# A change to a kernel

A Trainium2 kernel in raw Bass. Each change is traced through the code before it is run; then its result is given, and at the end why.

## The inputs

The reference program's inputs, by name, type and shape:

~~~text
x: float32 [64, 128, 128]
ctx_512: float32 [64, 120, 64]
L0_xattn_Wq: float32 [128, 128]
L0_xattn_Wkv: float32 [256, 64]
L0_xattn_Wo: float32 [128, 128]
L0_ffn_Wr: float32 [8, 128]
L0_ffn_br: float32 [8]
L0_ffn_W1: float32 [8, 512, 128]
L0_ffn_b1: float32 [8, 512]
L0_ffn_W2: float32 [8, 128, 512]
L0_ffn_b2: float32 [8, 128]
L1_xattn_ln1_g: float32 [128]
L1_xattn_ln1_b: float32 [128]
L1_xattn_ln2_g: float32 [128]
L1_xattn_ln2_b: float32 [128]
L1_xattn_a1_wq: float32 [16, 128, 32]
L1_xattn_a1_wk: float32 [16, 128, 32]
L1_xattn_a1_wv: float32 [16, 128, 32]
L1_xattn_a1_li1_w: float32 [512, 128]
L1_xattn_a1_li1_b: float32 [128]
L1_xattn_a1_lnx_g: float32 [128]
L1_xattn_a1_lnx_b: float32 [128]
L1_xattn_a1_lny_g: float32 [128]
L1_xattn_a1_lny_b: float32 [128]
L1_xattn_a1_ln3_g: float32 [128]
L1_xattn_a1_ln3_b: float32 [128]
L1_xattn_a1_li2_w: float32 [128, 512]
L1_xattn_a1_li2_b: float32 [512]
L1_xattn_a1_li3_w: float32 [512, 128]
L1_xattn_a1_li3_b: float32 [128]
L1_xattn_a2_wq: float32 [16, 128, 32]
L1_xattn_a2_wk: float32 [16, 64, 32]
L1_xattn_a2_wv: float32 [16, 64, 32]
L1_xattn_a2_li1_w: float32 [512, 128]
L1_xattn_a2_li1_b: float32 [128]
L1_xattn_a2_lnx_g: float32 [128]
L1_xattn_a2_lnx_b: float32 [128]
L1_xattn_a2_lny_g: float32 [64]
L1_xattn_a2_lny_b: float32 [64]
L1_xattn_a2_ln3_g: float32 [128]
L1_xattn_a2_ln3_b: float32 [128]
L1_xattn_a2_li2_w: float32 [128, 512]
L1_xattn_a2_li2_b: float32 [512]
L1_xattn_a2_li3_w: float32 [512, 128]
L1_xattn_a2_li3_b: float32 [128]
L1_ffn_router_w: float32 [128, 64]
L1_ffn_w1: float32 [64, 128, 128]
L1_ffn_w2: float32 [64, 64, 128]
~~~

## The kernel

This version passes the check below. Parts that the changes do not touch are left out, as marked.

~~~python
import concourse.bass as bass
from concourse import mybir
from contextlib import ExitStack
F32 = mybir.dt.float32
BF16 = mybir.dt.bfloat16
I32 = mybir.dt.int32
U32 = mybir.dt.uint32
ALU = mybir.AluOpType
ACT = mybir.ActivationFunctionType
AX = mybir.AxisListType
P = 128
TOK = 128
CTX = 120
LAT = 64
HEADS = 16
NG = 4
D0 = 8
D1 = 32
E0, FF0 = 8, 512
E1, TOPK, CAP, I1 = 64, 4, 128, 64
EPS = 1e-5
def positive(n):
    return not isinstance(n, int) or n > 0
class Unit:
    def __init__(self, base, i, per, r):
        self.base, self.i, self.per, self.r = base, i, per, r
# ... lines 27 to 30 left out
def build_program(nc, t, out, NB=64):
    NTOK = NB * TOK
    TILES0 = NB + E0
    PAD0 = NTOK
    SLOTS0 = E0 * NTOK + TILES0 * P
    SLOTS1 = E1 * CAP
    CROWS = TOPK * NTOK
# ... lines 38 to 41 left out
    list1_d = nc.dram_tensor("list1_d", (SLOTS1, 2), F32).ap()
    c_d = nc.dram_tensor("c_d", (CROWS, P), F32).ap()
    y127_d = nc.dram_tensor("y127_d", (E1, P), F32).ap()
    ctx = ExitStack()
    with ctx:
        def sb(name, shape, dt=F32):
            return ctx.enter_context(nc.sbuf_tensor(name, shape, dt))
        def sem(name):
            return ctx.enter_context(nc.semaphore(name))
        xres = sb("xres", [P, NB, P])
# ... lines 52 to 57 left out
        w1_1 = big[:, 0:8192].rearrange("p (e f) -> p e f", e=E1)
        w2_1 = big[:, 8192:12288].rearrange("p (e h) -> p e h", e=E1 // 2)
# ... lines 60 to 73 stand in the diff
        ltri = sb("ltri", [P, P], BF16)
        onesb = sb("onesb", [P, P], BF16)
        zeros = sb("zeros", [P, P])
        wqT0 = sb("wqT0", [P, P])
        wkvT0 = sb("wkvT0", [LAT, 2 * P])
        woT0 = sb("woT0", [P, P])
        wrT0 = sb("wrT0", [P, E0])
        br0 = sb("br0", [P, E0])
        rw1 = sb("rw1", [P, E1])
        wq, wk, wv, li1, li2, li3, bv = ([sb(f"{n}{a}", [P, 512]) for a in (1, 2)]
                                         for n in ("wq", "wk", "wv", "li1", "li2", "li3", "bv"))
        bq, bk, b2c = ([sb(f"{n}{a}", [P, 4]) for a in (1, 2)] for n in ("bq", "bk", "b2c"))
        li1b, li3b, g_ln, b_ln = ([sb(f"{n}{a}", [P, P]) for a in (1, 2)]
                                  for n in ("li1b", "li3b", "g_ln", "b_ln"))
        cols = sb("cols", [P, 2, 6])
        qT = sb("qT", [P, 2, 512])
        kT = sb("kT", [P, 512])
        kbd = sb("kbd", [P, NG, 512])
        vS = sb("vS", [P, 2, 512])
        nmax = sb("nmax", [P, 2, 4])
        prob = sb("prob", [P, 2, 512])
        pT = sb("pT", [P, 2, 512])
        pTm = sb("pTm", [P, 2, 512])
        den = sb("den", [P, 2, HEADS])
        rd = sb("rd", [P, HEADS])
        rdx = sb("rdx", [P, 512])
        rS = sb("rS", [P, 512])
        oT = sb("oT", [P, 2, 512])
        zS = sb("zS", [P, P])
        zT = sb("zT", [P, P])
# ... lines 104 to 107 left out
        xx = sb("xx", [P, P])
        shared = sb("shared", [P, 1024])
        xxb = shared[:, 0:512].rearrange("p (u d) -> p u d", d=P)
        hT = shared[:, 512:1024]
# ... lines 112 to 119 stand in the diff
        xnS = sb("xnS", [P, 2, P])
        xnT = sb("xnT", [P, P])
        st_h, st_x, st_c, st_3, st_n = (sb(n, [P, 10]) for n in
                                        ("st_h", "st_x", "st_c", "st_3", "st_n"))
        lg = sb("lg", [P, E1])
# ... lines 125 to 137 left out
        count1 = sb("count1", [P, E1])
        pos = sb("pos", [P, E1])
# ... lines 140 to 142 left out
        dest = sb("dest", [P, 2, 4], U32)
        pay = sb("pay", [P, 2, TOPK, 2])
# ... lines 145 to 160 left out
        nt_f = sb("nt_f", [1, E0])
        ends = sb("ends", [1, E0])
# ... lines 163 to 168 stand in the diff
        cb = [vS[:, 0, :], vS[:, 1, :], oT[:, 0, :], oT[:, 1, :]]
        poS = pT[:, 0, :].rearrange("p (b d) -> p b d", d=P)
        poT = pT[:, 1, :].rearrange("p (b d) -> p b d", d=P)
        csum2 = prob
# ... lines 173 to 179 stand in the diff
        s_const = sem("s_const")
        s_load0 = sem("s_load0")
# ... lines 182 to 184 left out
        s_made = sem("s_made")
        s_init = sem("s_init")
        s_c0 = sem("s_c0")
        s_prep = sem("s_prep")
        s_prep_pe = sem("s_prep_pe")
        s_q, s_k, s_v = sem("s_q"), sem("s_k"), sem("s_v")
        s_kd = [sem(f"s_kd{g}") for g in range(NG)]
# ... lines 192 to 195 left out
        s_pt = [sem("s_pt_even"), sem("s_pt_odd")]
        s_ptm = sem("s_ptm")
        s_pv = sem("s_pv")
        s_rd = sem("s_rd")
# ... lines 200 to 205 stand in the diff
        s_z, s_c = sem("s_z"), sem("s_c")
        s_ht = sem("s_ht")
        s_zT = sem("s_zT")
        s_qps, s_kps, s_vps = sem("s_qps"), sem("s_kps"), sem("s_vps")
# ... lines 210 to 213 left out
        s_xo = sem("s_xo")
        s_3var, s_3rstd = sem("s_3var"), sem("s_3rstd")
        s_z3, s_z3t, s_z3T = sem("s_z3"), sem("s_z3t"), sem("s_z3T")
        s_li2, s_gelu, s_li3 = sem("s_li2"), sem("s_gelu"), sem("s_li3")
        s_ss = sem("s_ss")
        s_sum = sem("s_sum")
        s_nvar, s_nrstd = sem("s_nvar"), sem("s_nrstd")
        s_xn, s_xnt, s_xnT = sem("s_xn"), sem("s_xnt"), sem("s_xnT")
        s_lgps = sem("s_lgps")
        s_lg = sem("s_lg")
        s_v8 = sem("s_v8")
# ... lines 225 to 228 left out
        s_cumr = sem("s_cumr")
        s_dest = sem("s_dest")
        s_xnd = [sem("s_xnd_even"), sem("s_xnd_odd")]
        s_sc = [sem("s_sc_even"), sem("s_sc_odd")]
        s_sc1 = [sem("s_sc1_even"), sem("s_sc1_odd")]
# ... lines 234 to 254 left out
        NINIT = -(-(SLOTS0 // P) // P) + 2
# ... lines 256 to 263 left out
            def n(self, each, k=0):
                return self.i * (self.per * each) + ((self.base + self.off) * each + k)
            def l(self, each, k=0):
                return self.i * (self.per * each) + (self.off * each + k)
            def b(self, each, k=0):
                return self.i * (2 * each) + (self.first * each + k)
            def gb(self, each, k=0):
                return self.i * (2 * each) + ((self.base + self.first) * each + k)
            def pair(self, each):
                return self.i * each + self.first // 2 * each
# ... lines 274 to 286 left out
        def pipeline_b(eng, half):
# ... lines 288 to 291 left out
            def fixed(p):
                def at(d):
                    q = p + d
                    if 2 <= q < 2 * NB - 2:
                        return seq(0, q + 2)
                    ends = {-2: (0, 0, 0), 0: (1, 1, 0), 2 * NB - 1: (2 * NB - 2, NB - 2, 1),
                            2 * NB + 1: (2 * NB - 1, NB - 1, 1)}
                    return Work(0, 4, *ends[q], NB) if q in ends else None
                return at
            for p in range(-6, 10):
                half(fixed(p))
# ... lines 303 to 309 stand in the diff
            for i in range(2):
# ... lines 311 to 325 left out
        def _(sp):
            x_v = t["x"].rearrange("b s d -> s b d")
# ... lines 328 to 333 stand in the diff
                              (rw1, "router")):
                sp.dma_start(dst[:, :], t[name]).then_inc(s_load0, 16)
            sp.dma_start(br0[:, :], t["br0"].partition_broadcast(P)).then_inc(s_load0, 16)
            def load_rest():
                sp.dma_start(xres[:, FIRST:NB, :], x_v[:, FIRST:NB, :]).then_inc(s_x[1], 16)
                sp.dma_start(ctx_sb[:, FIRST:NB, :], c_v[:, FIRST:NB, :]).then_inc(s_x[1], 16)
            def load_layer1():
                for a in range(2):
                    for n, dst in (("wq", wq), ("wk", wk), ("wv", wv), ("li1", li1), ("li2", li2),
                                   ("li3", li3), ("b2c", b2c)):
                        rows = LAT if (a == 1 and n in ("wk", "wv")) else P
                        sp.dma_start(dst[a][0:rows, :], t[f"{n}{a}"]).then_inc(s_load, 16)
                    for n, dst in (("li1b", li1b), ("li3b", li3b), ("g_ln", g_ln), ("b_ln", b_ln)):
                        sp.dma_start(dst[a][:, :], t[f"{n}{a}"].partition_broadcast(P)).then_inc(s_load, 16)
                    for k, n in enumerate(("lnxg", "lnxb", "lnyg", "lnyb", "ln3g", "ln3b")):
# ... lines 349 to 355 stand in the diff
                for at in range(0, rows, P):
                    n = min(P, rows - at)
                    sp.dma_start(list0_rows[at:at + n, :], padlist0[0:n, :]).then_inc(s_init, 16)
                list1_v = list1_d.rearrange("(p e) c -> p (e c)", e=E1)
                sp.dma_start(list1_v, padlist1[:, :].bitcast(F32)).then_inc(s_init, 16)
                sp.dma_start(xn0_d[NTOK:NTOK + P, :], zeros[:, :]).then_inc(s_init, 16)
# ... lines 362 to 411 left out
            def half_b(at):
                y, t3 = at(4), at(-3)
                if y and y.a == 0:
                    if positive(n := y.b(1, -1)):
                        sp.wait_ge(s_x2, n)
# ... lines 417 to 424 stand in the diff
            for s in range(2):
                sp.wait_ge(s_sc1[s], 64 * (NB // 2))
# ... lines 427 to 465 left out
        def _(pe):
# ... lines 467 to 483 left out
            def scores_ahead(u, h, g):
                if g < 2 and u:
                    scores(u, g + 2)
                if g >= 2 and h:
                    scores(h, g - 2)
            def transposes(u, g):
                T = u.T
                pe.wait_ge(s_exp, u.n(4, g + 1))
                if positive(n := u.n(2, g // 2)):
                    pe.wait_ge(s_pt[g % 2], n)
                for c in range(4):
                    last = tr(tbank[g % 2][0:T, c * P:(c + 1) * P],
                              prob[:, g % 2, c * T:(c + 1) * T], ident)
                last.then_inc(s_tr, 1)
# ... lines 498 to 519 left out
            def spread(u):
                pe.wait_ge(s_rd, u.n(1, 1))
                if positive(n := u.n(1, 0)):
                    pe.wait_ge(s_rs, n)
                for g in range(1 if u.base == 0 else 4):
                    w = slice(g * P, (g + 1) * P)
                    last = tr(dbank[:, w], rdx[:, w], ident)
                last.then_inc(s_r, 1)
            def router_transpose(v, b):
                pe.wait_ge(s_xn, v.gb(1, 1))
                tr(b[:, 0:P], xnS[:, v.bs, :], ident).then_inc(s_xnt, 1)
            def router_logits(v, b, w, n):
                pe.wait_ge(s_xnT, v.gb(1, 1))
                mm(b[:, 0:n], xnT[:, :], w[:, :], start=True, stop=True).then_inc(s_lgps, 1)
            def router_counts(v, b, n):
                pe.wait_ge(s_mask, v.gb(1, 1))
# ... lines 536 to 542 stand in the diff
                if h.base == 0:
                    pe.wait_ge(s_c, h.n(1, 1))
                elif h.a:
                    pe.wait_ge(s_c, h.gb(1, 1))
# ... lines 547 to 666 left out
            def project(h, b, w, x, T, done):
                for c in range(4):
# ... lines 669 to 751 stand in the diff
                pe.wait_ge(s_h, u.count(1, 1))
                pe.wait_ge(s_hT, u.count(1, -1))
                pe.nop(nofuse=True)
                tr(bank[4 + q][:, 0:P], glu[:, q, :], ident).then_inc(s_htr, 1)
# ... lines 756 to 804 left out
        def _(act):
# ... lines 806 to 816 left out
            def exps_ahead(u, h, g):
                if g < 2 and u:
                    exps(u, g + 2)
                if g >= 2 and h:
                    exps(h, g - 2)
            def pt_even(u, g):
                act.wait_ge(s_tr, u.n(4, g + 1))
                if positive(n := u.n(4, g - 1)):
                    act.wait_ge(s_pv, n)
                af(pT[0:u.T, 0, :], tbank[0][0:u.T, :], ACT.Copy).then_inc(s_pt[0], 1)
            def copy_spread(t, width):
                act.wait_ge(s_r, t.n(1, 1))
                if positive(n := t.n(1, 0)):
                    act.wait_ge(s_oT, n)
                af(rS[:, 0:width], dbank[:, 0:width], ACT.Copy).then_inc(s_rs, 1)
            def inputs_T(h):
                act.wait_ge(s_ht, h.n(1, 1))
                if h.base == 0 or h.a:
                    af(cT[:, :], m0[0:LAT, P:P + CTX], ACT.Copy)
                af(zT[:, :], m0[:, 0:P], ACT.Copy).then_inc(s_zT, 1)
            def copy_xnT(v, b):
                act.wait_ge(s_xnt, v.gb(1, 1))
                af(xnT[:, :], b[:, 0:P], ACT.Copy).then_inc(s_xnT, 1)
# ... lines 840 to 862 left out
            def relu(u, q):
                act.wait_ge(s_htr, u.count(1, 1))
                if positive(n := u.count(1, -1)):
                    act.wait_ge(s_yps, n)
# ... lines 867 to 908 stand in the diff
                act.wait_ge(s_h, u.count(1, -1))
                af(silu[:, q, 0:I1], bank[2 + q][:, 0:I1], ACT.Silu).then_inc(s_sil, 1)
            def last_slot(u, k, q):
                act.wait_ge(s_y, u.count(1, 1))
                af(ylast[96:128, k, :], bank[6 + q][96:128, 0:P], ACT.Copy).then_inc(s_yl, 1)
# ... lines 914 to 942 left out
        def _(pool):
            g_ = nc.gpsimd
            def rstd(st, rows=P, a=1.0, c=EPS):
                g_.tensor_scalar(st[0:rows, 8:9], st[0:rows, 7:8], a, c, ALU.mult, ALU.add)
                pool.drain()
                return g_.tensor_tensor(st[0:rows, 9:10], st[0:rows, 8:9], neghalf[0:rows, :], ALU.pow)
# ... lines 949 to 955 stand in the diff
                    pool.wait_ge(s_hvar, h2.n(1, 1))
                    pool.nop(nofuse=True)
                    rstd(st_h).then_inc(s_hrstd, 1)
                if t:
                    pool.wait_ge(s_nvar, t.n(1, 1))
# ... lines 961 to 980 left out
            def scatter(u, k, dst, idx):
                pool.wait_ge(s_y, u.count(1, 1))
                pool.nop(nofuse=True)
                g_.indirect_dma_start(out=dst, out_offset=bass.IndirectOffsetOnAxis(
                    ap=idx[:, k:k + 1].bitcast(U32), axis=0), in_=yS[:, k, :], in_offset=None,
                    bounds_check=dst.shape[0] - 1, oob_is_err=False)\
                    .then_inc(s_ysc[k], 16)
            def experts(n, base, src, dst, idx, ready):
# ... lines 989 to 994 left out
                def after(last):
                    for k in range(RING - LAG, RING):
                        scatter(Unit(base, last, RING, k), k, dst, idx)
# ... lines 998 to 1018 stand in the diff
                    if h2.a:
# ... lines 1020 to 1022 left out
                    if h2.a:
# ... lines 1024 to 1046 stand in the diff
                    rstd(st_x)
                    pool.drain()
                    pool.wait_ge(s_ht, h2.n(1, 0))
                    pool.nop(nofuse=True)
                    normalise(zS[:, :], xx[:, :], st_x).then_inc(s_z, 1)
                    if positive(n := h2.l(1, -3)):
                        pool.wait_ge(s_xo, n)
# ... lines 1054 to 1074 stand in the diff
            pool.wait_ge(s_c0, 16 * (CROWS // (4 * P)))
            def indices_there(u, k):
# ... lines 1077 to 1094 left out
        def _(dve):
            v_ = nc.vector
            def after():
                dve.drain()
            def copy(o, i):
                return v_.tensor_copy(o, i)
            def norm_stats(st, src, done, rows=P):
                v_.bn_stats(st[0:rows, 0:6], src)
                after()
                v_.bn_aggr(st[0:rows, 6:8], st[0:rows, 0:6]).then_inc(done, 1)
            def normalise(dst, src, st, rows=P):
                return v_.tensor_scalar(dst, src, st[0:rows, 6:7], st[0:rows, 9:10],
                                        ALU.subtract, ALU.mult)
# ... lines 1108 to 1115 left out
            def maxima_ahead(u, h, g):
                if g < 2 and u:
                    maxima(u, g + 2)
                if g >= 2 and h:
                    maxima(h, g - 2)
            def pt_odd(u, g):
                dve.wait_ge(s_tr, u.n(4, g + 1))
                if positive(n := u.n(4, g - 1)):
                    dve.wait_ge(s_pv, n)
                copy(pT[0:u.T, 1, :], tbank[1][0:u.T, :]).then_inc(s_pt[1], 1)
# ... lines 1126 to 1139 left out
            def finish_core(u, width):
                dve.wait_ge(s_rs, u.n(1, 1))
                dve.wait_ge(s_pv, u.n(4, 4))
                v_.tensor_tensor(oT[:, u.slot, 0:width], obank[:, 0:width], rS[:, 0:width],
                                 ALU.mult).then_inc(s_oT, 1)
            def bcast(col, n):
                return col.unsqueeze(2).to_broadcast([P, 4, n])
            v_.memset(zeros[:, :], 0.0).then_inc(s_made, 1)
            v_.memset(onesb[:, :], 1.0)
            v_.memset(count0[:, :], 0.0)
# ... lines 1150 to 1157 stand in the diff
            v_.tensor_scalar(wqT0[:, :], wqT0[:, :], float(D0) ** -0.5, None, ALU.mult)\
                .then_inc(s_made, 1)
# ... lines 1160 to 1262 left out
            v_.tensor_scalar(stile[:, :], etile[:, :], float(NTOK), None, ALU.mult)
            after()
# ... lines 1265 to 1270 stand in the diff
                if a:
                    after()
                copy(tmp[0:rk, :], cols[0:rk, a, 3:4].to_broadcast([rk, P])).then_inc(s_prep, 1)
# ... lines 1274 to 1340 left out
            def second_norm(h):
# ... lines 1342 to 1350 left out
                after()
                norm_stats(st_x, xx[:, :], s_xvar)
# ... lines 1353 to 1372 stand in the diff
                dve.nop(nofuse=True)
                v_.max(out=v8[:, :], in_=lg[:, :])
                after()
                v_.tensor_scalar(nv0[:, :], v8[:, 0:1], -1.0, None, ALU.mult).then_inc(s_v8, 1)
# ... lines 1377 to 1382 left out
                after()
                v_.tensor_reduce(mask_f[:, :], oh4[:, :, :].rearrange("p k e -> p e k"), AX.X, ALU.add)
# ... lines 1385 to 1402 stand in the diff
                v_.tensor_tensor(oh4s[:, :, :], oh4[:, :, :],
                                 posw[:, :].unsqueeze(1).to_broadcast([P, TOPK, E1]), ALU.mult)
# ... lines 1405 to 1408 left out
                v_.tensor_scalar(pay_i[:, s, :, 0], pay_i[:, s, :, 0], 2.0 * P, None, ALU.add)
# ... lines 1410 to 1458 stand in the diff
                    if positive(n := t.l(1, 0)):
                        dve.wait_ge(s_ss, n)
                    v_.tensor_tensor(xo[:, :], m0[:, 0:P], xxb[:, t.ring, :], ALU.add)\
# ... lines 1462 to 1478 stand in the diff
            after()
# ... lines 1480 to 1537 left out
                step_c(0, k)
# ... lines 1539 to 1560 stand in the diff
    for s in range(2):
# ... lines 1562 to 1565 left out
def layouts(np, a):
    c = np.ascontiguousarray
# ... lines 1568 to 1573 stand in the diff
    o["wrT0"] = c(a["L0_ffn_Wr"].T)
# ... lines 1575 to 1605 left out
    NB = a["x"].shape[0]
# ... lines 1607 to 1613 left out
~~~

## The check

Each version is built for the chip and then run in the instruction-level simulator with its race detector on. The run must end, and the outputs must be finite and agree with the reference within bounds. A version can fail by a data race, a semaphore race, a deadlock, NaN or inf, wrong values, a read of memory that it has not written, or a refusal by the build. The simulator fills memory that was never written with NaN and refuses most reads of bytes that still belong to an earlier tile. The race detector takes semaphore waits and drains, with what follows from them, as order. Queue order serves between TensorE's matmuls and transposes, except in the row-tile case below; on another engine it does not order a compute instruction's write after an earlier compute instruction's read, whatever the distance. It also counts as data races, when nothing orders them, two engines on one PSUM bank and 32-partition quadrant, reads included; two matmuls from different row tiles of one tiling mode into one bank and quadrant; and two Pool instructions in which different Q7 cores both read or both write the same 16 partitions, the cores being counted from each operand's start partition. A wait on an engine's compute instruction covers its earlier compute instructions. Most reads of SBUF or PSUM bytes last written under another tensor's name are refused, padding included.

## Change 1, to the kernel above

~~~diff
--- before.py
+++ after.py
@@ -60,14 +60,13 @@
         cst = sb("cst", [P, CST_WIDTH])
         cst_i = sb("cst_i", [P, CSTI_WIDTH], I32)
         ident = cst[:, 0:128]
-        ltri_f = cst[:, 128:256]
-        ones_h = cst[:, 256:384].rearrange("p (g c) -> p g c", g=NG)
-        ones32 = cst[:, 384:416]
-        iota64 = cst[:, 416:480]
-        slot0 = cst[:, 480:488]
-        kmask = cst[:, 488:492]
-        neghalf = cst[:, 493:494]
-        tilenum = cst[0:1, 494:494 + TILES0]
+        ones32 = cst[:, 128:160]
+        iota64 = cst[:, 160:224]
+        slot0 = cst[:, 224:232]
+        kmask = cst[:, 232:236]
+        neghalf = cst[:, 236:237]
+        tilenum = cst[0:1, 238:238 + TILES0]
+        pick = cst[:, 318:830].rearrange("p (c t) -> p c t", c=4)
         padlist0 = cst_i[:, 0:128]
         padlist1 = cst_i[:, 128:256]
         tokid = cst_i[:, 256:258]
@@ -112,8 +111,8 @@
         b2bc0 = shared[:, :].rearrange("p (e d) -> p e d", e=E0)
         xo = sb("xo", [P, P])
         ss = sb("ss", [P, P])
-        ssa = sb("ssa", [P, P])
-        ssb = sb("ssb", [P, P])
+        ssa = woT0
+        ssb = zeros
         xp = sb("xp", [P, 2, P])
         z3 = sb("z3", [P, P])
         z3T = sb("z3T", [P, P])
@@ -163,6 +162,12 @@
         etile, stile, btile = (rS[0:1, at:at + TILES0] for at in (0, P, 2 * P))
         etile_i = sb("etile_i", [1, TILES0], I32)
         base_i = sb("base_i", [1, TILES0], I32)
+        kT2 = pTm
+        pTb = kbd
+        pTmb = (prob, pT)
+        nm = padlist0.bitcast(F32)
+        nmT = padlist1.bitcast(F32)
+        lnden = rdx
         list1 = kbd[:, 0, 0:2 * (E1 + 4)].rearrange("p (e c) -> p e c", c=2)
         list1_i = list1.bitcast(I32)
         y127 = kbd[0:E1, 1, 0:P]
@@ -173,7 +178,9 @@
         acc = pTm[:, 0, :].rearrange("p (b d) -> p b d", d=P)
         acc2 = pTm[:, 1, :].rearrange("p (b d) -> p b d", d=P)
         outS = kT[:, :].rearrange("p (b d) -> p b d", d=P)
-        bank = [ctx.enter_context(nc.psum_tensor(f"bank{i}", [P, 512], F32)) for i in range(8)]
+        core = ctx.enter_context(nc.psum_tensor("core", [P, 4, 512], F32))
+        bank = [core[:, i, :] for i in range(4)]
+        bank += [ctx.enter_context(nc.psum_tensor(f"bank{i}", [P, 512], F32)) for i in range(4, 8)]
         sbank, tbank = bank[0:2], bank[2:4]
         obank, dbank = bank[4], bank[5]
         m0, m1 = bank[6], bank[7]
@@ -200,6 +207,10 @@
         s_r = sem("s_r")
         s_rs = sem("s_rs")
         s_oT = sem("s_oT")
+        s_score, s_nm, s_nmt, s_nmT = sem("s_score"), sem("s_nm"), sem("s_nmt"), sem("s_nmT")
+        s_scoreT, s_pexp, s_pmask = sem("s_scoreT"), sem("s_pexp"), sem("s_pmask")
+        s_den, s_ln, s_rden = sem("s_den"), sem("s_ln"), sem("s_rden")
+        s_val, s_oTb = sem("s_val"), sem("s_oTb")
         s_hvar, s_hrstd = sem("s_hvar"), sem("s_hrstd")
         s_xvar, s_xrstd = sem("s_xvar"), sem("s_xrstd")
         s_cvar, s_crstd = sem("s_cvar"), sem("s_crstd")
@@ -303,7 +314,7 @@
             with eng.Fori(3, NPAIR - 1) as i:
                 for r in range(4):
                     half(lambda d: seq(i, r + d))
-            for p in range(2 * NB - 6, 2 * NB + 7):
+            for p in range(2 * NB - 6, 2 * NB + 8):
                 half(fixed(p))
         def ring_rounds(eng, n, step, after):
             rounds = n // RING
@@ -328,6 +339,7 @@
             c_v = t["ctx"].rearrange("b s d -> s b d")
             sp.dma_start(cst[:, :], t["cst"]).then_inc(s_const, 16)
             sp.dma_start(cst_i[:, :], t["cst_i"]).then_inc(s_const, 16)
+            sp.dma_start(xx[:, :], t["ltri"]).then_inc(s_const, 16)
             sp.dma_start(xres[:, 0:FIRST, :], x_v[:, 0:FIRST, :]).then_inc(s_x[0], 16)
             sp.dma_start(ctx_sb[:, 0:FIRST, :], c_v[:, 0:FIRST, :]).then_inc(s_x[0], 16)
             for dst, name in ((wqT0, "wqT0"), (wkvT0, "wkvT0"), (woT0, "woT0"), (wrT0, "wrT0"),
@@ -349,7 +361,7 @@
                         rows = LAT if (a == 1 and n.startswith("lny")) else P
                         sp.dma_start(cols[0:rows, a, k:k + 1], t[f"{n}{a}"]).then_inc(s_load, 16)
             def start_lists():
-                sp.wait_ge(s_const, 32)
+                sp.wait_ge(s_const, 48)
                 sp.wait_ge(s_made, 2)
                 rows = SLOTS0 // P
                 list0_rows = list0_d.rearrange("(r q) o -> r (q o)", q=P)
@@ -417,8 +429,6 @@
                         sp.nop(nofuse=True)
                     sp.dma_start(yb[:, y.bs, :], y0_d[bass.ds(y.batch * P, P), :])\
                         .then_inc(s_y0[y.bs], 16)
-                if at(1):
-                    spread_keys(at(1))
                 if t3 and t3.a:
                     store_xn(t3, xn1_d)
             pipeline_b(sp, half_b)
@@ -536,7 +546,7 @@
                 mm(b[:, 0:n], ltri[:, :], mask_b[:, 0:n], start=True, stop=True)
                 mm(b[:, n:2 * n], onesb[:, :], mask_b[:, 0:n], start=True, stop=True)\
                     .then_inc(s_cum, 1)
-            pe.wait_ge(s_const, 32)
+            pe.wait_ge(s_const, 48)
             pe.wait_ge(s_load0, 16 * 6)
             pe.wait_ge(s_made, 4)
             def inputs_T(h):
@@ -669,83 +679,124 @@
                     last = mm(b[:, c * T:(c + 1) * T], w[:, c * P:(c + 1) * P], x,
                               start=True, stop=True)
                 last.then_inc(done, 1)
+            def score_rows(u):
+                s, T = u.slot, u.T
+                pe.wait_ge(s_q, u.n(1, 1))
+                pe.wait_ge(s_k, u.n(1, 1))
+                if positive(n := u.l(2, 0)):
+                    pe.wait_ge(s_pexp, n)
+                for c in range(4):
+                    for g in range(NG):
+                        r = slice(32 * g, 32 * g + 32)
+                        last = mm(core[:, g, c * T:(c + 1) * T], qT[r, s, c * P:(c + 1) * P],
+                                  kT2[r, s, c * T:(c + 1) * T], start=True, stop=True)
+                last.then_inc(s_score, 1)
+            def denominators(t):
+                pe.wait_ge(s_pexp, t.l(2, 2))
+                if positive(n := t.l(1, 0)):
+                    pe.wait_ge(s_ln, n)
+                if t.off or not isinstance(t.i, int):
+                    pe.wait_ge(s_v, t.n(1, 1))
+                for g in range(NG):
+                    for c in range(4):
+                        last = mm(dbank[32 * c:32 * c + 32, g * P:(g + 1) * P],
+                                  ones32[0:t.T, :], pTb[0:t.T, g, c * P:(c + 1) * P],
+                                  start=True, stop=True)
+                last.then_inc(s_den, 1)
+            def values_b(t):
+                s, T = t.slot, t.T
+                pe.wait_ge(s_v, t.n(1, 1))
+                if t.a == 0:
+                    pe.wait_ge(s_pmask, t.b(2, 2))
+                for g in range(NG):
+                    w = pTb[:, g, :] if t.a else pTmb[g // 2][:, g % 2, :]
+                    for c in range(4):
+                        last = mm(obank[32 * c:32 * c + 32, g * P:(g + 1) * P],
+                                  vS[0:T, s, (4 * c + g) * 32:(4 * c + g + 1) * 32],
+                                  w[0:T, c * P:(c + 1) * P], start=True, stop=True)
+                last.then_inc(s_val, 1)
+            def score_columns(u):
+                s, T = u.slot, u.T
+                pe.wait_ge(s_nmT, u.l(1, 1))
+                for c in range(4):
+                    for g in range(NG):
+                        r = slice(32 * g, 32 * g + 32)
+                        mm(core[0:T, g, c * P:(c + 1) * P], kT2[r, s, c * T:(c + 1) * T],
+                           qT[r, s, c * P:(c + 1) * P], start=(c == 0), stop=False,
+                           skip_group_check=True)
+                    for g in range(NG):
+                        r = slice(32 * g, 32 * g + 32)
+                        last = mm(core[0:T, g, c * P:(c + 1) * P], pick[r, c, 0:T], nmT[r, :],
+                                  start=False, stop=(c == 3), skip_group_check=True)
+                last.then_inc(s_scoreT, 1)
             def half_b(at):
-                u, t, t2, t3, t4, h, h2 = at(0), at(-1), at(-2), at(-3), at(-4), at(1), at(2)
+                u, t, t2, t3, t4, t5, h, h2 = (at(0), at(-1), at(-2), at(-3), at(-4), at(-5),
+                                               at(1), at(2))
                 y = cT if h and h.a else zT
-                scores_ahead(u, h, 0)
                 if u:
-                    transposes(u, 0)
+                    score_rows(u)
+                if t:
+                    denominators(t)
+                    values_b(t)
+                if t3:
+                    pe.wait_ge(s_gelu, t3.l(1, 1))
+                if t2:
+                    pe.wait_ge(s_z3, t2.l(1, 1))
+                    tr(m1[:, 0:P], z3[:, :], ident).then_inc(s_z3t, 1)
+                if t4 and t4.a:
+                    pe.wait_ge(s_xn, t4.gb(1, 1))
+                    tr(m1[:, P:2 * P], xnS[:, t4.bs, :], ident).then_inc(s_xnt, 1)
+                if t2:
+                    pe.wait_ge(s_z3T, t2.l(1, 1))
+                if t4 and t4.a:
+                    pe.wait_ge(s_xnT, t4.gb(1, 1))
+                if t3:
+                    for c in range(4):
+                        last = mm(m1[:, 0:P], hT[:, c * P:(c + 1) * P], li3[t3.a][:, c * P:(c + 1) * P],
+                                  start=(c == 0), stop=(c == 3))
+                    last.then_inc(s_li3, 1)
                 if h:
                     pe.wait_ge(s_zT, h.n(1, 1))
-                    project(h, m0, wq[h.a], zT[:, :], TOK, s_qps)
+                if u:
+                    pe.wait_ge(s_nm, u.l(1, 1))
+                    tr(m0[:, 0:P], nm[:, :], ident).then_inc(s_nmt, 1)
+                if h:
+                    if t:
+                        pe.wait_ge(s_ln, t.l(1, 1))
+                    project(h, dbank, wk[h.a][0:h.rk, :], y[:, :], h.T, s_kps)
+                if u:
+                    score_columns(u)
+                if h:
+                    if t:
+                        pe.wait_ge(s_oTb, t.l(1, 1))
+                    project(h, obank, wq[h.a], zT[:, :], TOK, s_qps)
                 if t2:
                     if t3:
                         pe.wait_ge(s_sum, t3.l(1, 1))
-                    pe.wait_ge(s_z3, t2.l(1, 1))
-                    tr(m1[:, 0:P], z3[:, :], ident).then_inc(s_z3t, 1)
-                if t:
-                    if t4 and t4.a:
-                        pe.wait_ge(s_lg, t4.gb(1, 1))
-                    spread(t)
-                    values(t, 3)
-                if h:
-                    pe.wait_ge(s_q, h.n(1, 1))
-                    project(h, m0, wk[h.a][0:h.rk, :], y[:, :], h.T, s_kps)
-                scores_ahead(u, h, 1)
-                if u:
-                    transposes(u, 1)
-                if t2:
-                    pe.wait_ge(s_z3T, t2.l(1, 1))
                     for c in range(4):
                         last = mm(m1[:, c * P:(c + 1) * P], li2[t2.a][:, c * P:(c + 1) * P],
                                   z3T[:, :], start=True, stop=True)
                     last.then_inc(s_li2, 1)
-                if h:
-                    pe.wait_ge(s_k, h.n(1, 1))
-                    mm(m0[0:h.T, :], y[:, :], wv[h.a][0:h.rk, :], start=True, stop=True)\
-                        .then_inc(s_vps, 1)
-                if u:
-                    values(u, 0)
-                scores_ahead(u, h, 2)
-                if u:
-                    transposes(u, 2)
                 if t:
-                    if h:
-                        pe.wait_ge(s_v, h.n(1, 1))
-                    pe.wait_ge(s_oT, t.n(1, 1))
+                    pe.wait_ge(s_oTb, t.l(1, 1))
                     for g in range(4):
                         last = mm(m0[:, 0:P], oT[:, t.slot, g * P:(g + 1) * P],
                                   li1[t.a][:, g * P:(g + 1) * P], start=(g == 0), stop=(g == 3))
                     last.then_inc(s_li1, 1)
-                if t and (t3 and t3.a or t4 and t4.a):
-                    pe.wait_ge(s_rs, t.n(1, 1))
-                if t3 and t3.a:
-                    router_transpose(t3, dbank)
+                if h:
+                    pe.wait_ge(s_k, h.n(1, 1))
+                    mm(dbank[0:h.T, :], y[:, :], wv[h.a][0:h.rk, :], start=True, stop=True)\
+                        .then_inc(s_vps, 1)
+                if t:
+                    pe.wait_ge(s_xo, t.l(1, 1))
                 if t4 and t4.a:
-                    router_counts(t4, dbank, E1)
-                if u:
-                    values(u, 1)
-                scores_ahead(u, h, 3)
-                if u:
-                    transposes(u, 3)
-                if t2:
-                    pe.wait_ge(s_gelu, t2.l(1, 1))
-                    for c in range(4):
-                        last = mm(m1[:, 0:P], hT[:, c * P:(c + 1) * P], li3[t2.a][:, c * P:(c + 1) * P],
-                                  start=(c == 0), stop=(c == 3))
-                    last.then_inc(s_li3, 1)
-                if t3 and t3.a:
-                    router_logits(t3, dbank, rw1, E1)
-                if u:
-                    values(u, 2)
+                    router_logits(t4, m0, rw1, E1)
+                    pe.wait_ge(s_lg, t4.gb(1, 1))
+                if t5 and t5.a:
+                    router_counts(t5, m0, E1)
+                    pe.wait_ge(s_cumr, t5.gb(1, 1))
                 if h2:
-                    if t:
-                        pe.wait_ge(s_xo, t.l(1, 1))
-                    elif h:
-                        pe.wait_ge(s_v, h.n(1, 1))
                     inputs_T(h2)
-                if t4 and t4.a:
-                    pe.wait_ge(s_cumr, t4.gb(1, 1))
             pipeline_b(pe, half_b)
             pe.wait_ge(s_w1, 32)
             def glu_t(u, q):
@@ -867,42 +918,52 @@
                 af(h0T[:, q, :], bank[4 + q][:, :], ACT.Relu).then_inc(s_hT, 1)
             ring_rounds(act, TILES0, lambda i, k, more: relu(Unit(0, i, RING, k), k % 2),
                         lambda last: None)
+            def keys(h):
+                act.wait_ge(s_kps, h.l(1, 1))
+                T = h.T
+                for c in range(4):
+                    last = af(kT2[:, h.slot, c * T:(c + 1) * T], dbank[:, c * T:(c + 1) * T],
+                              ACT.Identity, bias=bk[h.a][:, c:c + 1])
+                last.then_inc(s_k, 1)
             def half_b(at):
-                u, t, t2, t3, t4, h, h2 = at(0), at(-1), at(-2), at(-3), at(-4), at(1), at(2)
-                if u:
-                    pt_even(u, 0)
+                u, t, t2, t4, t5, h = at(0), at(-1), at(-2), at(-4), at(-5), at(1)
+                if h:
+                    inputs_T(h)
+                if t:
+                    act.wait_ge(s_den, t.l(1, 1))
+                    af(lnden[:, :], dbank[:, :], ACT.Ln).then_inc(s_ln, 1)
+                    act.wait_ge(s_ln, t.l(1, 1))
+                    if positive(n := t.l(1, 0)):
+                        act.wait_ge(s_oTb, n)
+                    af(rS[:, :], lnden[:, :], ACT.Exp, scale=-1.0).then_inc(s_rden, 1)
                 if t2:
                     act.wait_ge(s_z3t, t2.l(1, 1))
                     af(z3T[:, :], m1[:, 0:P], ACT.Copy).then_inc(s_z3T, 1)
-                if t:
-                    copy_spread(t, 512)
-                exps_ahead(u, h, 0)
-                exps_ahead(u, h, 1)
                 if t4 and t4.a:
-                    act.wait_ge(s_v8, t4.b(1, 1))
+                    act.wait_ge(s_xnt, t4.gb(1, 1))
+                    af(xnT[:, :], m1[:, P:2 * P], ACT.Copy).then_inc(s_xnT, 1)
+                if u:
+                    act.wait_ge(s_nmt, u.l(1, 1))
+                    af(nmT[:, :], m0[:, 0:P], ACT.Copy).then_inc(s_nmT, 1)
+                if h:
+                    keys(h)
+                if u:
+                    act.wait_ge(s_scoreT, u.l(1, 1))
+                    if positive(n := u.l(1, 0)):
+                        act.wait_ge(s_val, n)
+                    for k in range(2):
+                        af(pTb[0:u.T, 2 * k:2 * k + 2, :], core[0:u.T, 2 * k:2 * k + 2, :], ACT.Exp)\
+                            .then_inc(s_pexp, 1)
+                if t5 and t5.a:
+                    act.wait_ge(s_v8, t5.b(1, 1))
                     af(expl[:, :], lg[:, :], ACT.Exp, bias=nv0[:, :], accum_out=esum[:, :])
                     af(e4[:, :], v8[:, 0:TOPK], ACT.Exp, bias=nv0[:, :]).then_inc(s_el, 1)
                 if t2:
                     act.wait_ge(s_li2, t2.l(1, 1))
-                    if positive(n := t2.l(1, 0)):
-                        act.wait_ge(s_li3, n)
                     for c in range(4):
                         last = af(hT[:, c * P:(c + 1) * P], m1[:, c * P:(c + 1) * P], ACT.Gelu,
                                   bias=b2c[t2.a][:, c:c + 1])
                     last.then_inc(s_gelu, 1)
-                if u:
-                    pt_even(u, 2)
-                exps_ahead(u, h, 2)
-                if t3 and t3.a:
-                    copy_xnT(t3, dbank)
-                exps_ahead(u, h, 3)
-                if t3 and t3.a:
-                    act.wait_ge(s_lgps, t3.gb(1, 1))
-                    if positive(n := t3.b(1, 0)):
-                        act.wait_ge(s_dest, t3.gb(1, 0))
-                    af(lg[:, :], dbank[:, 0:E1], ACT.Copy).then_inc(s_lg, 1)
-                if h2:
-                    inputs_T(h2)
             pipeline_b(act, half_b)
             def silu_part(u, q):
                 act.wait_ge(s_hps, u.count(1, 1))
@@ -949,7 +1010,7 @@
             def normalise(dst, src, st, rows=P):
                 return g_.tensor_scalar(dst, src, st[0:rows, 6:7], st[0:rows, 9:10],
                                         ALU.subtract, ALU.mult)
-            pool.wait_ge(s_const, 32)
+            pool.wait_ge(s_const, 48)
             def half_a(at):
                 t, t3, h2 = at(-1), at(-3), at(2)
                 if h2:
@@ -998,21 +1059,32 @@
                 ring_rounds(pool, n, step, after)
             for s in range(2):
                 pool.wait_ge(s_xnd[s], 16 * (NB // 2))
+            pool.wait_ge(s_c0, 16 * (CROWS // (4 * P)))
             experts(TILES0, 0, xn0_d, y0_d, ids,
                     lambda u, k: pool.wait_ge(s_ids[k], u.i * 16 + 16))
-            def mask_chunk(u, g):
-                pool.wait_ge(s_pt[g % 2], u.n(2, g // 2 + 1))
+            def mask_pair(u, k):
+                pool.wait_ge(s_pexp, u.l(2, k + 1))
                 pool.nop(nofuse=True)
-                pool.wait_ge(s_pv, u.n(4, g - 1))
-                pool.nop(nofuse=True)
-                g_.affine_select(out=pTm[:, g % 2, :], in_=pT[:, g % 2, :], compare_op=ALU.is_gt,
-                                 fill=0.0, base=0, pattern=[[0, 4], [-1, P]],
-                                 channel_multiplier=1).then_inc(s_ptm, 1)
+                if k == 0 and positive(n := u.l(1, 0)):
+                    pool.wait_ge(s_val, n)
+                    pool.nop(nofuse=True)
+                g_.affine_select(out=pTmb[k][:, :, :].rearrange("p g (c s) -> p (g c) s", c=4),
+                                 in_=pTb[:, 2 * k:2 * k + 2, :].rearrange("p g (c s) -> p (g c) s", c=4),
+                                 compare_op=ALU.is_gt, fill=0.0, base=0, pattern=[[0, 8], [-1, P]],
+                                 channel_multiplier=1).then_inc(s_pmask, 1)
             def half_b(at):
-                u, t, t2, t3, t5, h2 = at(0), at(-1), at(-2), at(-3), at(-5), at(2)
-                masked = u and u.a == 0
-                if masked:
-                    mask_chunk(u, 0)
+                u, t, t2, t3, t6, h2 = at(0), at(-1), at(-2), at(-3), at(-6), at(2)
+                if t2:
+                    g_.tensor_tensor(ssa[:, :], xxb[:, t2.ring, :], xo[:, :], ALU.add)
+                    pool.drain()
+                    if t2.a:
+                        g_.tensor_tensor(ssb[:, :], ssa[:, :], xres[:, t2.batch, :], ALU.add)
+                        pool.drain()
+                    if positive(n := t2.l(1, 0)):
+                        pool.wait_ge(s_sum, n)
+                        pool.nop(nofuse=True)
+                    g_.tensor_tensor(ss[:, :], (ssb if t2.a else ssa)[:, :], li3b[t2.a][:, :], ALU.add)\
+                        .then_inc(s_ss, 1)
                 if h2:
                     pool.wait_ge(s_hvar, h2.n(1, 1))
                     pool.nop(nofuse=True)
@@ -1024,23 +1096,10 @@
                         pool.wait_ge(s_cvar, h2.b(1, 1))
                         pool.nop(nofuse=True)
                         rstd(st_c, CTX).then_inc(s_crstd, 1)
-                if masked:
-                    mask_chunk(u, 1)
                 if t3 and t3.a:
                     pool.wait_ge(s_nvar, t3.gb(1, 1))
                     pool.nop(nofuse=True)
                     rstd(st_n).then_inc(s_nrstd, 1)
-                if t2:
-                    g_.tensor_tensor(ssa[:, :], xxb[:, t2.ring, :], xo[:, :], ALU.add)
-                    pool.drain()
-                    if t2.a:
-                        g_.tensor_tensor(ssb[:, :], ssa[:, :], xres[:, t2.batch, :], ALU.add)
-                        pool.drain()
-                    if positive(n := t2.l(1, 0)):
-                        pool.wait_ge(s_sum, n)
-                        pool.nop(nofuse=True)
-                    g_.tensor_tensor(ss[:, :], (ssb if t2.a else ssa)[:, :], li3b[t2.a][:, :], ALU.add)\
-                        .then_inc(s_ss, 1)
                 if h2:
                     pool.wait_ge(s_xvar, h2.l(1, 1))
                     pool.nop(nofuse=True)
@@ -1054,21 +1113,21 @@
                         pool.nop(nofuse=True)
                     g_.tensor_tensor(xxb[:, h2.ring, :], xx[:, :], li1b[h2.a][:, :], ALU.add)\
                         .then_inc(s_xxb, 1)
-                if masked:
-                    mask_chunk(u, 2)
-                    mask_chunk(u, 3)
+                if t6 and t6.a:
+                    pool.wait_ge(s_dest, t6.gb(1, 1))
+                    pool.nop(nofuse=True)
+                    for k in range(TOPK):
+                        g_.indirect_dma_start(out=list1_d, out_offset=bass.IndirectOffsetOnAxis(
+                            ap=dest[:, t6.bs, k:k + 1], axis=0), in_=pay[:, t6.bs, k, :],
+                            in_offset=None, bounds_check=SLOTS1 - 1, oob_is_err=False)\
+                            .then_inc(s_sc1[t6.bs], 16)
+                if u and u.a == 0:
+                    mask_pair(u, 0)
+                    mask_pair(u, 1)
                 if t:
                     pool.wait_ge(s_3var, t.l(1, 1))
                     pool.nop(nofuse=True)
                     rstd(st_3).then_inc(s_3rstd, 1)
-                if t5 and t5.a:
-                    pool.wait_ge(s_dest, t5.gb(1, 1))
-                    pool.nop(nofuse=True)
-                    for k in range(TOPK):
-                        g_.indirect_dma_start(out=list1_d, out_offset=bass.IndirectOffsetOnAxis(
-                            ap=dest[:, t5.bs, k:k + 1], axis=0), in_=pay[:, t5.bs, k, :],
-                            in_offset=None, bounds_check=SLOTS1 - 1, oob_is_err=False)\
-                            .then_inc(s_sc1[t5.bs], 16)
             pipeline_b(pool, half_b)
             for s in range(2):
                 pool.wait_ge(s_xnd[s], 16 * NB)
@@ -1150,8 +1209,8 @@
             v_.memset(count1[:, :], 0.0)
             v_.memset(vS[:, :, :], 0.0)
             v_.memset(kbd[:, :, :], 0.0).then_inc(s_made, 1)
-            dve.wait_ge(s_const, 32)
-            copy(ltri[:, :], ltri_f).then_inc(s_made, 1)
+            dve.wait_ge(s_const, 48)
+            copy(ltri[:, :], xx[:, :]).then_inc(s_made, 1)
             for s in range(2):
                 copy(pay_i[:, s, :, 0], cst_i[:, 258 + 4 * s:262 + 4 * s])
             dve.wait_ge(s_load0, 16 * 6)
@@ -1265,6 +1324,8 @@
             v_.scalar_tensor_tensor(base_i[:, :], btile[:, :], float(P), stile[:, :], ALU.mult, ALU.add)
             copy(etile_i[:, :], etile[:, :]).then_inc(s_map, 1)
             SCALE = float(D1) ** -0.5
+            dve.wait_ge(s_init, 16 * NINIT)
+            v_.memset(nm[:, :], 0.0)
             dve.wait_ge(s_load, 16 * N_LOADS)
             for a in range(2):
                 rk = LAT if a else P
@@ -1353,20 +1414,12 @@
             def queries(h):
                 dve.wait_ge(s_qps, h.n(1, 1))
                 v_.tensor_tensor(qT[:, h.slot, :].rearrange("p (c t) -> p c t", c=4),
-                                 m0[:, :].rearrange("p (c t) -> p c t", c=4),
+                                 obank[:, :].rearrange("p (c t) -> p c t", c=4),
                                  bcast(bq[h.a][:, :], TOK), ALU.add).then_inc(s_q, 1)
-            def keys(h):
-                T = h.T
-                dve.wait_ge(s_kps, h.l(1, 1))
-                dve.wait_ge(s_kd[3], h.n(16, 0))
-                v_.tensor_tensor(kT[:, 0:4 * T].rearrange("p (c t) -> p c t", c=4),
-                                 m0[:, 0:4 * T].rearrange("p (c t) -> p c t", c=4),
-                                 bcast(bk[h.a][:, :], T), ALU.add).then_inc(s_k, 1)
             def values(h):
                 T = h.T
                 dve.wait_ge(s_vps, h.l(1, 1))
-                dve.wait_ge(s_pv, h.n(4, -4))
-                v_.tensor_tensor(vS[0:T, h.slot, :], m0[0:T, :], bv[h.a][0:T, :], ALU.add)\
+                v_.tensor_tensor(vS[0:T, h.slot, :], dbank[0:T, :], bv[h.a][0:T, :], ALU.add)\
                     .then_inc(s_v, 1)
             def choose(v):
                 dve.wait_ge(s_lg, v.gb(1, 1))
@@ -1385,18 +1438,18 @@
                 after()
                 copy(mask_b[:, :], mask_f[:, :]).then_inc(s_mask, 1)
             def positions(v):
-                if positive(n := v.pair(64)):
-                    dve.wait_ge(s_sc1[v.bs], n)
                 dve.wait_ge(s_cum, v.gb(1, 1))
-                v_.tensor_tensor(pos[:, :], dbank[:, 0:E1], count1[:, :], ALU.add)
-                after()
-                v_.tensor_tensor(count1[:, :], dbank[:, E1:2 * E1], count1[:, :], ALU.add)\
+                v_.tensor_tensor(pos[:, :], m0[:, 0:E1], count1[:, :], ALU.add)
+                after()
+                v_.tensor_tensor(count1[:, :], m0[:, E1:2 * E1], count1[:, :], ALU.add)\
                     .then_inc(s_cumr, 1)
                 v_.scalar_tensor_tensor(posw[:, :], pos[:, :], float(E1), iota64, ALU.mult, ALU.add)
                 v_.scalar_tensor_tensor(over[:, :], pos[:, :], float(CAP), mask_f[:, :],
                                         ALU.is_ge, ALU.mult).then_inc(s_pos, 1)
             def destinations(v):
                 s = v.bs
+                if positive(n := v.pair(64)):
+                    dve.wait_ge(s_sc1[v.bs], n)
                 dve.wait_ge(s_pos, v.b(1, 1))
                 dve.wait_ge(s_el, v.b(1, 1))
                 v_.reciprocal(rsum[:, :], esum[:, :])
@@ -1410,49 +1463,47 @@
                 v_.tensor_scalar(pay[:, s, :, 1], e4[:, :], rsum[:, :], None, ALU.mult)
                 after()
                 copy(dest[:, s, :], dest_f[:, :]).then_inc(s_dest, 1)
+            def row_maxima(u):
+                T = u.T
+                dve.wait_ge(s_score, u.l(1, 1))
+                v_.tensor_reduce(nm[:, :].rearrange("p (g k) -> p g k", g=NG)[:, :, 0:4],
+                                 core[:, :, 0:4 * T].rearrange("p g (c t) -> p g c t", c=4),
+                                 AX.X, ALU.max, negate=True).then_inc(s_nm, 1)
             def half_b(at):
-                u, t, t2, t3, t4, t5 = at(0), at(-1), at(-2), at(-3), at(-4), at(-5)
+                u, t, t2, t3, t4, t5, t6 = (at(0), at(-1), at(-2), at(-3), at(-4), at(-5), at(-6))
                 h, h2 = at(1), at(2)
-                maxima_ahead(u, h, 0)
                 if t2:
                     dve.wait_ge(s_3rstd, t2.l(1, 1))
                     normalise(z3[:, :], xo[:, :], st_3).then_inc(s_z3, 1)
-                if h:
-                    queries(h)
+                if u:
+                    row_maxima(u)
+                if t:
+                    dve.wait_ge(s_rden, t.l(1, 1))
+                    dve.wait_ge(s_val, t.l(1, 1))
+                    v_.tensor_tensor(oT[:, t.slot, :], obank[:, :], rS[:, :], ALU.mult)\
+                        .then_inc(s_oTb, 1)
+                if t3:
+                    dve.wait_ge(s_ss, t3.l(1, 1))
+                    dve.wait_ge(s_li3, t3.l(1, 1))
+                    dst = xres[:, t3.batch, :] if t3.a else xp[:, t3.bs, :]
+                    v_.tensor_tensor(dst, m1[:, 0:P], ss[:, :], ALU.add).then_inc(s_sum, 1)
+                    after()
+                    if t3.a:
+                        norm_stats(st_n, xres[:, t3.batch, :], s_nvar)
                 if h2:
-                    if h2.a:
-                        dve.wait_ge(s_sum, t3.l(1, 1))
-                        dve.nop(nofuse=True)
                     first_norm(h2)
                     if h2.a:
                         context_norm(h2, 0)
-                if t:
-                    finish_core(t, 512)
-                if t3 and t3.a:
-                    dve.wait_ge(s_sum, t3.l(1, 1))
-                    dve.nop(nofuse=True)
-                    norm_stats(st_n, xres[:, t3.batch, :], s_nvar)
-                if h:
-                    keys(h)
-                maxima_ahead(u, h, 1)
-                if t4 and t4.a:
-                    choose(t4)
-                if u:
-                    pt_odd(u, 1)
-                if h:
-                    values(h)
+                if t6 and t6.a:
+                    destinations(t6)
+                if t5 and t5.a:
+                    choose(t5)
                 if h2:
                     second_norm(h2)
-                if t3 and t3.a:
-                    dve.wait_ge(s_nrstd, t3.gb(1, 1))
-                    dve.wait_ge(s_xnd[t3.bs], t3.pair(16) + 16 * (NB // 2))
-                    normalise(xnS[:, t3.bs, :], xres[:, t3.batch, :], st_n).then_inc(s_xn, 1)
-                if t5 and t5.a:
-                    destinations(t5)
-                maxima_ahead(u, h, 2)
-                if h2:
                     if h2.a:
                         context_norm(h2, 1)
+                if h:
+                    queries(h)
                 if t:
                     dve.wait_ge(s_li1, t.n(1, 1))
                     dve.wait_ge(s_xxb, t.l(1, 1))
@@ -1462,17 +1513,17 @@
                         .then_inc(s_xo, 1)
                     after()
                     norm_stats(st_3, xo[:, :], s_3var)
-                maxima_ahead(u, h, 3)
-                if u:
-                    denominators(u)
-                    pt_odd(u, 3)
+                if h:
+                    values(h)
                 if t4 and t4.a:
-                    positions(t4)
-                if t2:
-                    dve.wait_ge(s_ss, t2.l(1, 1))
-                    dve.wait_ge(s_li3, t2.l(1, 1))
-                    dst = xres[:, t2.batch, :] if t2.a else xp[:, t2.bs, :]
-                    v_.tensor_tensor(dst, m1[:, 0:P], ss[:, :], ALU.add).then_inc(s_sum, 1)
+                    dve.wait_ge(s_lgps, t4.gb(1, 1))
+                    copy(lg[:, :], m0[:, 0:E1]).then_inc(s_lg, 1)
+                if t5 and t5.a:
+                    positions(t5)
+                if t3 and t3.a:
+                    dve.wait_ge(s_nrstd, t3.gb(1, 1))
+                    dve.wait_ge(s_xnd[t3.bs], t3.pair(16) + 16 * (NB // 2))
+                    normalise(xnS[:, t3.bs, :], xres[:, t3.batch, :], st_n).then_inc(s_xn, 1)
             pipeline_b(dve, half_b)
             dve.wait_ge(s_l1, 16)
             v_.memset(list1[:, E1:E1 + 4, :], 0.0)
@@ -1539,22 +1590,21 @@
             with dve.Fori(1, NB // RC) as i:
                 for k in range(RC):
                     step_c(i, k)
-CST_WIDTH = 494 + 80
+CST_WIDTH = 238 + 80 + 512
 CSTI_WIDTH = 256 + 2 + 8
 def constants(np, NB):
     ntok = NB * TOK
     c = np.zeros((P, CST_WIDTH), np.float32)
     p = np.arange(P)
     c[:, 0:128] = np.eye(P)
-    c[:, 128:256] = p[:, None] < p[None, :]
-    for g in range(NG):
-        c[:, 256 + 32 * g + 8 * g:256 + 32 * g + 8 * g + 8] = 1.0
-    c[:, 384:416] = 1.0
-    c[:, 416:480] = np.arange(E1)
-    c[:, 480:488] = np.arange(E0) * ntok
-    c[:, 488:492] = (p[:, None] // D0) % 4 == np.arange(4)
-    c[:, 493] = -0.5
-    c[:, 494:574] = np.arange(80)
+    c[:, 128:160] = 1.0
+    c[:, 160:224] = np.arange(E1)
+    c[:, 224:232] = np.arange(E0) * ntok
+    c[:, 232:236] = (p[:, None] // D0) % 4 == np.arange(4)
+    c[:, 236] = -0.5
+    c[:, 238:318] = np.arange(80)
+    for k in range(4):
+        c[p % 32 == k, 318 + 128 * k:318 + 128 * k + 128] = 1.0
     n = np.zeros((P, CSTI_WIDTH), np.int32)
     n[:, 0:128] = ntok + np.arange(P)
     n[:, 128:256:2] = (TOPK * ntok + p)[:, None]
@@ -1568,6 +1618,7 @@
     o = {"x": a["x"], "ctx": a["ctx_512"]}
     NB = a["x"].shape[0]
     o["cst"], o["cst_i"] = constants(np, NB)
+    o["ltri"] = np.triu(np.ones((P, P), np.float32), 1)
     o["wqT0"] = c(a["L0_xattn_Wq"].T)
     o["wkvT0"] = c(a["L0_xattn_Wkv"].T)
     o["woT0"] = c(a["L0_xattn_Wo"].T.reshape(4, 4, D0, P).transpose(1, 0, 2, 3).reshape(P, P))
~~~

### Trace

1. Hunks in order.
 - cst is repacked; `pick` is new at columns 318:830.
 - `ssa`, `ssb` alias `woT0`, `zeros`.
 - Aliases `kT2`, `pTb`, `pTmb`, `nm`, `nmT`, `lnden` appear; `padlist0`/`padlist1` are reused.
 - Banks 0 to 3 become one tensor `core`.
 - New semaphores s_score to s_oTb.
 - The tail loop runs to 2*NB+7.
 - `ltri` is loaded into `xx` by DMA; s_const waits become 48.
 - SP loses `spread_keys`.
 - PE gets `score_rows`, `denominators`, `values_b`, `score_columns` and a reordered `half_b`.
 - ACT gets `keys`, Ln/Exp and a two-part exp; DVE gets `row_maxima`; the lg copy moves to DVE.
 - Pool gets `mask_pair`, the ss block moves to the top, and the scatter moves to t6.
 - DVE queries and values read obank and dbank; host constants follow.

2. Constants. Columns 0:128, 128:160, 160:224, 224:232, 232:236, 236, 238:318 and 318:830 match `constants`, and CST_WIDTH = 238+80+512 = 830. `xx` is loaded before `copy(ltri[:, :], xx[:, :])`, behind `dve.wait_ge(s_const, 48)`, and 48 is the total of three DMAs. Closed.

3. Loop bounds. `fixed` maps q = -2, 0, 2..2NB-3, 2NB-1, 2NB+1 to units. The list at both ends shows a=0 at even q; the a=1 end entries sit at odd q. The last t6 has q = 2NB+1, hence p = 2NB+7, which `range(2*NB-6, 2*NB+8)` includes. Fori starts at p=10 and ends at 121 for NB=64; the tail begins at 122. No gap.

4. Does the row tiling put two row tiles in one bank? `core[:, g, c*T:(c+1)*T]` takes rows 32g for bank g, so each bank has one row tile; the `pick[r, c, 0:T]` matmuls also keep rows 32g in bank g. `denominators` uses full K and column tiles 32c, which lie in different quadrants of dbank. Closed.

5. Accumulation in `score_columns`. `start=(c == 0)` clears the bank's bits once. At c=1 the kT2 matmul has start=False on columns whose bits are clear, so it overwrites, and the pick matmul then adds. The Trainium skill's PSUM page states exactly this: clear bits overwrite, set bits add, and the first flag clears the whole bank. T=120 still touches all four quadrants. Row 32g+c of nmT holds minus the maximum for (g, c), and `pick` selects p%32 == c. Values are right.

6. `nm` bytes. The DMA that reads padlist0 is covered by `dve.wait_ge(s_init, 16 * NINIT)`, then the memset fills all 128 columns, so the transpose reads no stale column. nmT is written whole by ACT, after s_nmt, which follows s_nm and hence that wait. Closed.

7. Head layout. Chunk g with column block c gives head 4c+g in `vS[0:T, s, (4*c+g)*32...]`, and `qT[r, s, c*P...]` with r = 32g is also feature 128c+32g. The two agree.

8. ss block at the top of Pool. `xo` of t2 was finished in the previous trip, where Pool waited on s_3var, which DVE raises after xo. The write to `xxb[:, h2.ring, :]` comes after the ssa read and a `pool.drain()`. Closed.

9. Bank 7 (m1), a middle trip, p=9: t2 has q=7 and t4 has q=5, with a=1. PE issues `tr(m1[:, 0:P], z3[:, :], ident).then_inc(s_z3t, 1)`, then `pe.wait_ge(s_xn, t4.gb(1, 1))`, then `tr(m1[:, P:2 * P], xnS[:, t4.bs, :], ident).then_inc(s_xnt, 1)`. Only afterwards does it wait for `s_z3T`. ACT does `act.wait_ge(s_z3t, t2.l(1, 1))` and `af(z3T[:, :], m1[:, 0:P], ACT.Copy)`, and waits on s_xnt only after that.
 Is the ACT read ordered with the second transpose? ACT has waited only for the first. The s_xn that PE waits on was raised by DVE at the end of trip p-1, before this ACT read, so it gives no order after it. Both accesses cover all 128 partitions of bank 7; disjoint columns do not help. The PSUM page says that two engines on one bank and quadrant collide even at disjoint columns, with an error and wrong data. The check counts it as a data race. This occurs on every trip with t2 and t4.a together, from p=7 (t4 q=3, t2 q=5) on.

10. dbank, early trips. At p=2, h is q=3: PE writes `mm(dbank[0:h.T, :], ...)` with s_vps, and DVE's `values` reads dbank and raises s_v for q=3. At p=3, `denominators(t)` has t = q 2 and waits for `s_v, t.n(1, 1)`, which is q=2's, not q=3's. `score_rows(u)` waits s_q and s_k of q=3; DVE raises s_q before `values`, and s_k is ACT's. In the middle s_lg or s_cumr of the previous trip, raised after `values`, would cover it; at p=2 neither t4.a nor t5.a exists. s_pexp comes from ACT and does not cover the DVE read. So PE may write dbank while DVE reads it, a second unordered pair.

11. Deadlock. In trip p PE needs z3 of t2 (DVE's first act), z3T (ACT after rden), then s_nm and s_nmT. DVE's `row_maxima` needs s_score, issued first by PE. ACT's Ln needs s_den, also early in PE. Pool's ss for t2 waits on s_sum of t3, which DVE reaches after s_val and s_li3, neither of which needs that ss. No cycle appears.

12. Operands. `row_maxima` reads one PSUM tensor on VectorE and writes SBUF; Pool's new operands (pTb, prob, pT) are all SBUF; Ln and Exp read PSUM or SBUF on ScalarE. Space hardly changes: cst grows 1 KiB per partition while ssa and ssb free 1 KiB.

13. Weighing. The m1 pair of step 9 is unordered on every schedule and recurs through the loop, and the dbank pair of step 10 is unordered earlier. Both are PSUM bank races, and no build refusal or deadlock was found ahead of them. The forecast is a data race reported by the detector.

Verdict before the run: it fails with a data race (chance of passing: 4 in 100).

### Result

The version failed with a data race.

~~~text
PsumBankConflict: PSUM bank conflict (core 0): PE WRITE(bank5) and the earlier DVE READ(bank5) both use PSUM bank 5, partitions 0-31, and nothing orders them: the earlier instruction is DVE instruction #2558 and engine PE is only synchronized with DVE instructions through #2557.
Prior Instruction I-14079 : DVE TensorTensor wait:S[s_vps]>=4 out=[dt.float32@vS_set+512:[[1024, 120], [1, 512]]] in=[dt.float32@bank5_set:[[512, 120], [1, 512]], dt.float32@bv2_set:[[512, 120], [1, 512]]] op=AluOpType.add  update:S[s_v]++1
Current Instruction I-4975 :  PE Matmult wait:S[s_v]>=67 out=[dt.float32@bank5_set:[[512, 32], [1, 128]]] in=[dt.float32@kbd_set:[[2048, 128], [1, 128]], dt.float32@cst_set+128:[[830, 128], [1, 32]]] start_tensor_calc=True stop_tensor_calc=True tile_size=(128, 32) tile_position=(0, 0) 
~~~

## Trying a fix

Step 10 found it: bank5 is dbank, the DVE read with s_vps>=4 is `values` for q=3, and the PE write behind s_v>=67 is `denominators` for q=2. PE needs s_v of `u`, here 68. Step 9's m1 pair is mended too.

~~~diff
--- before.py
+++ after.py
@@ -737,4 +737,6 @@
                     score_rows(u)
                 if t:
+                    if u:
+                        pe.wait_ge(s_v, u.n(1, 1))
                     denominators(t)
                     values_b(t)
@@ -744,10 +746,8 @@
                     pe.wait_ge(s_z3, t2.l(1, 1))
                     tr(m1[:, 0:P], z3[:, :], ident).then_inc(s_z3t, 1)
+                    pe.wait_ge(s_z3T, t2.l(1, 1))
                 if t4 and t4.a:
                     pe.wait_ge(s_xn, t4.gb(1, 1))
                     tr(m1[:, P:2 * P], xnS[:, t4.bs, :], ident).then_inc(s_xnt, 1)
-                if t2:
-                    pe.wait_ge(s_z3T, t2.l(1, 1))
-                if t4 and t4.a:
                     pe.wait_ge(s_xnT, t4.gb(1, 1))
                 if t3:
~~~

Both bank conflicts close: `denominators` now follows the previous trip's DVE read of dbank, and the second m1 transpose follows ACT's z3T copy. Neither wait closes a cycle, since `values` ran one trip earlier and ACT copies z3T before it waits on s_xnt. Counts and space stay. The risk is a further fault, at phase borders or behind left-out lines, that the first stop hid. Chance of passing: 72 in 100.

The patched version passed the check.

The pass confirms that the two hunks together leave no conflict the check reports; neither hunk was tested alone, and the patched version was not run on a chip. Both orders are missing ones, so this is a cure. The s_v wait could also stand at the end of the previous trip, after the s_vps matmul. With it, the t.n wait on s_v is redundant where `u` exists. The second m1 transpose gives up its overlap with ACT's z3T copy.

## Why change 1 failed

The Trainium skill's PSUM page decides both pairs: two engines on one bank and quadrant need an order, reads included, even at disjoint columns. Before the change the value projection went to m0, and `pe.wait_ge(s_v, h.n(1, 1))` stood before the next matmul into it; the change removed that wait. The page measures a TensorE write racing a VectorE read as `PSUM_COLLISION` with wrong data, so a chip is exposed too if the two overlap.

The trace in hindsight. Step 10 decided it, and its pair is the one reported. Step 13 put the m1 pair of step 9 first in its reasons but also noted that the dbank pair comes earlier, and the run stopped there. The m1 pair follows from the code, but no message reported it, and the patched version orders it as well. Step 3's Fori end of 121 rests on the left-out value of NPAIR. The pass of the patched version bears out steps 11 and 12 on deadlock and operands for this check (build and simulator) only, not for a chip.

To carry over. When a PSUM bank gets a new sequence of users across pipeline trips, check in the first trips, before later-stage waits exist, that the next TensorE write is ordered after the last reader: for instance by that reader's own count, or by a count raised by a later compute instruction on the same engine, as s_lg and s_cumr do here in the middle trips. The previous unit's count does not cover it.
